# Split of the low-half computation of the transposed probabilities between PE, ScalarE and VectorE, with scores and maxima issued earlier in the attention pipeline

A Trainium2 kernel in raw Bass, reviewed for correctness before it was run.

## The reference

~~~python
import numpy as np
import jax
import jax.numpy as jnp
def _softmax(x, axis=-1):
    return jax.nn.softmax(x, axis=axis)
def _gelu(x):
    return jax.nn.gelu(x, approximate=True)
def _silu(x):
    return jax.nn.silu(x)
def _sigmoid(x):
    return jax.nn.sigmoid(x)
def _layernorm(x, axis=-1, eps=1e-05):
    m = jnp.mean(x, axis=axis, keepdims=True)
    v = jnp.var(x, axis=axis, keepdims=True)
    return (x - m) / jnp.sqrt(v + eps)
def _scatter_add(tgt, idx, src, axis=0):
    return tgt.at[idx].add(src)
def _segment_sum(src, seg, n):
    return jax.ops.segment_sum(src, seg, n)
kernel_name = 'mk_xattn_ffn_d1_seqx_r8_3265c2'
def setup_inputs(seed: int=0):
    np.random.seed(seed)
    _w = jnp.asarray
    def _rec_inputs():
        import jax
        import jax.numpy as jnp
        _rk = jax.random.key(seed)
        x = 7.22e-05 + 1 * jax.random.normal(jax.random.fold_in(_rk, 1), (32, 128, 128), jnp.float32)
        _lenS = 128 - jax.random.randint(jax.random.fold_in(_rk, 7), (32,), 0, max(1, 128 // 4) + 1, jnp.int32)
        _lenS2 = 128 - jax.random.randint(jax.random.fold_in(_rk, 8), (32,), 0, max(1, 128 // 4) + 1, jnp.int32)
        _ctx_1024P = jax.random.normal(jax.random.fold_in(_rk, 11), (32, 16, 128), jnp.float32)
        _ctx_1024c = jax.random.dirichlet(jax.random.fold_in(_rk, 511), 0.3 * jnp.ones((16,), jnp.float32), (32, 128))
        _ctx_1024t = jnp.einsum('bsk,bkd->bsd', _ctx_1024c, _ctx_1024P)
        _ctx_1024t = _ctx_1024t * jax.lax.rsqrt(jnp.mean(jnp.square(_ctx_1024t)) + 1e-12) * 0.953939
        ctx_1024 = 4.13588e-05 + 0.999923 * (_ctx_1024t + 0.3 * jax.random.normal(jax.random.fold_in(_rk, 611), (32, 128, 128), jnp.float32))
        return (x, ctx_1024)
    x, ctx_1024 = _rec_inputs()
    def _L0_xattn_setup():
        import jax, jax.numpy as jnp
        import numpy as np
        D_MODEL = 128
        H = 16
        D_K = D_MODEL // H
        B = 4
        S = 256
        key = jax.random.key(seed)
        ks = jax.random.split(key, 11)
        s = 1.0 / np.sqrt(D_MODEL)
        return {'q': jax.random.normal(ks[0], (B, S, D_MODEL), jnp.float32), 'k': jax.random.normal(ks[1], (B, S, D_MODEL), jnp.float32), 'v': jax.random.normal(ks[2], (B, S, D_MODEL), jnp.float32), 'w_q': jax.random.normal(ks[3], (D_MODEL, D_MODEL), jnp.float32) * s, 'b_q': jnp.zeros((D_MODEL,), jnp.float32), 'w_k': jax.random.normal(ks[4], (D_MODEL, D_MODEL), jnp.float32) * s, 'b_k': jnp.zeros((D_MODEL,), jnp.float32), 'w_v': jax.random.normal(ks[5], (D_MODEL, D_MODEL), jnp.float32) * s, 'b_v': jnp.zeros((D_MODEL,), jnp.float32), 'w_o': jax.random.normal(ks[6], (D_MODEL, D_MODEL), jnp.float32) * s, 'b_o': jnp.zeros((D_MODEL,), jnp.float32)}
    _L0_xattn_all = _L0_xattn_setup()
    _L0_xattn_in = {k: v for k, v in _L0_xattn_all.items() if k in ('w_q', 'b_q', 'w_k', 'b_k', 'w_v', 'b_v', 'w_o', 'b_o')}
    del _L0_xattn_all
    def _L0_ffn_setup():
        import jax, jax.numpy as jnp
        import numpy as np
        B, S, H = (2, 256, 128)
        E, I, K = (8, 512, 2)
        def _moe_forward(x, gate_w, wg, wu, wd):
            b, s, h = x.shape
            x_flat = x.reshape(-1, h)
            logits = x_flat @ gate_w.T
            top_v, top_i = jax.lax.top_k(logits, K)
            probs = jax.nn.softmax(top_v.astype(jnp.float32), axis=-1).astype(logits.dtype)
            one_hot = jax.nn.one_hot(top_i, E, dtype=probs.dtype)
            combine = jnp.einsum('tk,tke->et', probs, one_hot)
            def body(acc, ws):
                wge, wue, wde, we = ws
                hidden = jax.nn.silu(x_flat @ wge.T) * (x_flat @ wue.T)
                return (acc + we[:, None] * (hidden @ wde.T), None)
            out, _ = jax.lax.scan(body, jnp.zeros_like(x_flat), (wg, wu, wd, combine))
            return out.reshape(b, s, h)
        key = jax.random.key(seed)
        ks = jax.random.split(key, 5)
        scale_h = 1.0 / np.sqrt(H)
        scale_i = 1.0 / np.sqrt(I)
        x = jax.random.normal(ks[0], (B, S, H), dtype=jnp.float32)
        gate_w = jax.random.normal(ks[1], (E, H), dtype=jnp.float32) * scale_h
        wg = jax.random.normal(ks[2], (E, I, H), dtype=jnp.float32) * scale_h
        wu = jax.random.normal(ks[3], (E, I, H), dtype=jnp.float32) * scale_h
        wd = jax.random.normal(ks[4], (E, H, I), dtype=jnp.float32) * scale_i
        return {'x': x, 'gate_w': gate_w, 'wg': wg, 'wu': wu, 'wd': wd}
    _L0_ffn_all = _L0_ffn_setup()
    _L0_ffn_in = {k: v for k, v in _L0_ffn_all.items() if k in ('gate_w', 'wg', 'wu', 'wd')}
    del _L0_ffn_all
    return {'x': x, 'ctx_1024': ctx_1024, 'L0_xattn_w_q': _L0_xattn_in['w_q'], 'L0_xattn_b_q': _L0_xattn_in['b_q'], 'L0_xattn_w_k': _L0_xattn_in['w_k'], 'L0_xattn_b_k': _L0_xattn_in['b_k'], 'L0_xattn_w_v': _L0_xattn_in['w_v'], 'L0_xattn_b_v': _L0_xattn_in['b_v'], 'L0_xattn_w_o': _L0_xattn_in['w_o'], 'L0_xattn_b_o': _L0_xattn_in['b_o'], 'L0_ffn_gate_w': _L0_ffn_in['gate_w'], 'L0_ffn_wg': _L0_ffn_in['wg'], 'L0_ffn_wu': _L0_ffn_in['wu'], 'L0_ffn_wd': _L0_ffn_in['wd']}
def reference(x, ctx_1024, L0_xattn_w_q, L0_xattn_b_q, L0_xattn_w_k, L0_xattn_b_k, L0_xattn_w_v, L0_xattn_b_v, L0_xattn_w_o, L0_xattn_b_o, L0_ffn_gate_w, L0_ffn_wg, L0_ffn_wu, L0_ffn_wd):
    import jax
    import jax.numpy as jnp
    def _L0_xattn_ref(q, k, v, w_q, b_q, w_k, b_k, w_v, b_v, w_o, b_o):
        import jax, jax.numpy as jnp
        import numpy as np
        D_MODEL = 128
        H = 16
        D_K = D_MODEL // H
        B = 4
        S = 256
        Bq, Sq, _ = q.shape
        query = q @ w_q.T + b_q
        key_ = k @ w_k.T + b_k
        value = v @ w_v.T + b_v
        query = query.reshape(Bq, Sq, H, D_K).transpose(0, 2, 1, 3)
        key_ = key_.reshape(Bq, Sq, H, D_K).transpose(0, 2, 1, 3)
        value = value.reshape(Bq, Sq, H, D_K).transpose(0, 2, 1, 3)
        scale = 1.0 / jnp.sqrt(jnp.asarray(D_K, query.dtype))
        scores = jnp.einsum('bhqd,bhkd->bhqk', query, key_) * scale
        causal = jnp.tril(jnp.ones((Sq, Sq), bool))
        scores = jnp.where(causal[None, None], scores, -jnp.inf)
        attn = jax.nn.softmax(scores, axis=-1)
        x = jnp.einsum('bhqk,bhkd->bhqd', attn, value)
        x = x.transpose(0, 2, 1, 3).reshape(Bq, Sq, H * D_K)
        return x @ w_o.T + b_o
    def _L0_ffn_ref(x, gate_w, wg, wu, wd):
        import jax, jax.numpy as jnp
        import numpy as np
        B, S, H = (2, 256, 128)
        E, I, K = (8, 512, 2)
        def _moe_forward(x, gate_w, wg, wu, wd):
            b, s, h = x.shape
            x_flat = x.reshape(-1, h)
            logits = x_flat @ gate_w.T
            top_v, top_i = jax.lax.top_k(logits, K)
            probs = jax.nn.softmax(top_v.astype(jnp.float32), axis=-1).astype(logits.dtype)
            one_hot = jax.nn.one_hot(top_i, E, dtype=probs.dtype)
            combine = jnp.einsum('tk,tke->et', probs, one_hot)
            def body(acc, ws):
                wge, wue, wde, we = ws
                hidden = jax.nn.silu(x_flat @ wge.T) * (x_flat @ wue.T)
                return (acc + we[:, None] * (hidden @ wde.T), None)
            out, _ = jax.lax.scan(body, jnp.zeros_like(x_flat), (wg, wu, wd, combine))
            return out.reshape(b, s, h)
        return _moe_forward(x, gate_w, wg, wu, wd)
    x = x + _L0_xattn_ref(_layernorm(x, axis=-1), ctx_1024, ctx_1024, L0_xattn_w_q, L0_xattn_b_q, L0_xattn_w_k, L0_xattn_b_k, L0_xattn_w_v, L0_xattn_b_v, L0_xattn_w_o, L0_xattn_b_o)
    x = x + _L0_ffn_ref(_layernorm(x, axis=-1), L0_ffn_gate_w, L0_ffn_wg, L0_ffn_wu, L0_ffn_wd)
    return x
_drawn_inputs = setup_inputs
def setup_inputs(seed=0):
    import zlib
    import numpy as np
    out = dict(_drawn_inputs(seed))
    spreads = {'L0_xattn_b_q': (0.0, 0.1),
     'L0_xattn_b_k': (0.0, 0.1),
     'L0_xattn_b_v': (0.0, 0.1),
     'L0_xattn_b_o': (0.0, 0.1)}
    factors = {}
    for name, (base, spread) in spreads.items():
        noise = np.random.default_rng([zlib.crc32(name.encode()), seed]).standard_normal(out[name].shape)
        drawn = base * np.exp(spread * noise) if base else spread * noise
        out[name] = jnp.asarray(drawn.astype(out[name].dtype))
    for name, factor in factors.items():
        out[name] = (out[name] * factor).astype(out[name].dtype)
    return out
~~~

## The kernel before

This version passed the check below.

Parts that the change does not touch are left out, as marked.

~~~python
import concourse.bass as bass
from concourse import mybir
from contextlib import ExitStack
F32 = mybir.dt.float32
F16 = mybir.dt.float16
BF16 = mybir.dt.bfloat16
I32 = mybir.dt.int32
U32 = mybir.dt.uint32
ALU = mybir.AluOpType
ACT = mybir.ActivationFunctionType
AX_X = mybir.AxisListType.X
P = 128
NB = 32
H = 16
DK = P // H
HG = 4
HU = H // 2
E = 8
FF = 512
FC = FF // P
T = NB * P
GB = 4
NG = NB // GB
GT = GB * P
EPS = 1e-5
WSCALE = 64.0
VSCALE = 16.0
PSCALE = 1024.0
VW = 2 * (DK + 1)
TW = 256
NT = 2 * T // TW + E - 1
REG = T + TW
DUMP = E * REG
RW = P + 4
MAGIC = 0x5F3759DF
NPAIR = NB // 2
SM, SMALL = {}, 0
# ... lines 38 to 40 left out
def settle(eng, semaphore, count, spare):
    eng.wait_ge(semaphore, count)
    if not isinstance(count, int):
        eng.sem_inc(spare, 1)
def after(eng, semaphore, count):
    if not (isinstance(count, int) and count <= 0):
        eng.wait_ge(semaphore, count)
def on(n, low, high):
    return n is None or low <= n < high
def build(nc, a, out):
    with ExitStack() as ctx:
        def sb(name, shape, dt=F32):
            return ctx.enter_context(nc.sbuf_tensor(name, shape, dt))
        def sem(name):
            return ctx.enter_context(nc.semaphore(name))
        x = sb("x", [P, NB, P])
        qc = sb("qc", [P, HG, T], F16)
        kc = sb("kc", [P, HG, T], F16)
        v1 = sb("v1", [P, NB, H, 2 * (DK + 1)], F16)
        kexp = sb("kexp", [P, 2, HG, 4, P], F16)
        wgh = sb("wgh", [P, E, FF], F16)
        wgl = sb("wgl", [P, E, FF], F16)
        wuh = sb("wuh", [P, E, FF], F16)
        wul = sb("wul", [P, E, FF], F16)
        wd = sb("wd", [P, E, FC, P])
        stage = sb("stage", [P, 1024])
        ctxT = sb("ctxT", [P, 2, GT])
        wq = sb("wq", [P, P])
        wk = sb("wk", [P, P])
        wv = sb("wv", [P, P])
        wo = sb("wo", [P, P])
        bias = sb("bias", [P, 4])
        bqs = sb("bqs", [P, 1])
        bob = sb("bob", [P, P])
        gate = sb("gate", [P, E])
        identf = sb("identf", [P, P])
        maskf = sb("maskf", [P, P])
        upperf = sb("upperf", [P, P])
        identb = sb("identb", [P, P], BF16)
        upperb = sb("upperb", [P, P], BF16)
        onesb = sb("onesb", [P, P], BF16)
        mask4 = sb("mask4", [P, 4, P], BF16)
        sel8 = sb("sel8", [P, HU, P], BF16)
        stackq = sb("stackq", [P, 2, HG, P], F16)
        stackk = sb("stackk", [P, 2, HG, P], F16)
        ones = sb("ones", [P, P])
        small = sb("small", [P, SMALL])
        stats = sb("stats", [P, NB, 6])
        mv = sb("mv", [P, NB, 2])
        rstd = sb("rstd", [P, NB])
        sd = sb("sd", [P, NB])
        nr = sb("nr", [P, NB])
        eps = sb("eps", [P, 1])
        xn = sb("xn", [P, GB, P])
        xnT = sb("xnT", [P, GT])
        hi = sb("hi", [P, 2, GT], F16)
        lo = sb("lo", [P, 2, GT], F16)
        negm = sb("negm", [P, 2, HU])
        negmT = sb("negmT", [P, P], BF16)
# ... lines 100 to 159 left out
        S = ctx.enter_context(nc.psum_tensor("S", [P, 4, 512], F32))
        PT = ctx.enter_context(nc.psum_tensor("PT", [P, 2, 512], F32))
        M0 = ctx.enter_context(nc.psum_tensor("M0", [P, 512], F32))
        M1 = ctx.enter_context(nc.psum_tensor("M1", [P, 512], F32))
        RANK, LOGI = 400, 432
        slots = nc.dram_tensor("slots", [DUMP + TW, RW], F32, kind="Internal").ap()
        ys = nc.dram_tensor("ys", [2 * T + TW, P], F32, kind="Internal").ap()
        (s_w, s_c, s_x, s_set, s_setp, s_setq, s_wraw, s_wd, s_wsc, s_wconv) = [sem(n) for n in (
            "weights_in", "consts_in", "x_in", "setup_dve", "setup_pe", "setup_pool",
            "ffn_raw_in", "wd_in", "ffn_split_chain", "ffn_split")]
        s_ctx = [sem("ctx_in_0"), sem("ctx_in_1")]
        (s_st, s_rt, s_xn, s_xnT, s_xnTc, s_kv, s_q, s_hi, s_lo, s_v, s_vl, s_stk, s_stka, s_stkv) = [sem(n) for n in (
            "ln_chain", "root_ready", "xn_ready", "xnT_psum", "xnT_copied", "kv_psum", "q_psum", "hi_ready",
            "lo_ready", "v_high", "v_low", "stacked_psum", "stacked_act", "stacked_dve")]
        s_spare_pool, s_spare_dve = sem("spare_pool"), sem("spare_dve")
        s_kx = [sem("kexp_in_0"), sem("kexp_in_1")]
        (s_sc, s_nm, s_mT, s_mTc, s_sh, s_pr, s_pT, s_pTa, s_pTv, s_pv, s_rs, s_no, s_oT, s_oTc, s_pj,
         s_x2) = [sem(n) for n in (
            "scores_psum", "negmax_ready", "maxT_psum", "maxT_copied", "shifted", "probs_ready",
            "probsT_psum", "probsT_high", "probsT_low", "pv_psum", "rsum_ready", "attn_normed", "oT_psum",
            "oT_copied", "proj_psum", "x2_ready")]
        (s_ra, s_seed, s_nw, s_rows, s_tq, s_rTc, s_lg, s_lgc, s_mx, s_top, s_hotc, s_hot, s_ed, s_rw, s_rk, s_rkc,
         s_pp, s_pos, s_padr, s_zero) = [sem(n) for n in (
            "ln2_chain", "seed_ready", "newton_chain", "rows_ready", "xn2T_psum", "xn2T_copied", "logits_psum",
            "logits_copied", "top_values", "top_ready", "choice_chain", "chosen_ready", "top_exp", "weights_chain",
            "rank_psum", "rank_copied", "position_chain", "positions_ready", "pad_tile_ready", "tok_ready")]
        s_scat = [sem("scattered_0"), sem("scattered_1")]
        (s_tt, s_tot, s_tab, s_padw, s_dump) = [sem(n) for n in (
            "totals_psum", "table_chain", "table_ready", "padding_stored", "dump_stored")]
        s_xt = [sem(f"tile_in_{i}") for i in range(4)]
        (s_tT, s_th, s_tl, s_g, s_u, s_sg, s_h, s_y, s_yw, s_out) = [sem(n) for n in (
            "tileT_psum", "tile_high", "tile_low", "gate_psum", "up_psum", "silu_ready", "hidden_ready", "y_psum",
            "y_weighted", "out_stored")]
        s_add = [sem(f"outputs_scattered_{i}") for i in range(4)]
        s_yin = [sem(f"results_in_{i}") for i in range(4)]
# ... lines 195 to 199 left out
        SCORE_SCALE = float(DK) ** -0.5
        @block.sync
        def _(sp):
            for i in range(2):
                sp.dma_start(x[:, 8 * i:8 * i + 8, :], xf[:, 8 * i:8 * i + 8, :]).then_inc(s_x, 16)
            for t, n in ((wq, "wqT"), (wk, "wkT"), (wv, "wvT"), (wo, "woT"), (bias, "bias"), (gate, "gateT")):
                sp.dma_start(t[:], a[n]).then_inc(s_w, 16)
            for t, n in ((identf, "ident"), (maskf, "mask"), (upperf, "upper"), (small, "small")):
                sp.dma_start(t[:], a[n]).then_inc(s_c, 16)
            sp.dma_start(stackf.rearrange("p a g m -> p (a g m)"), a["stackq"]).then_inc(s_c, 16)
# ... lines 210 to 228 left out
            def pair(h, n):
                if on(n, 0, NPAIR - 1):
                    sp.wait_ge(s_sc, h * 4 + 2)
                    expand(h * 2 + 2, 0)
                if on(n, 0, NPAIR - 1):
                    sp.wait_ge(s_sc, h * 4 + 4)
                    expand(h * 2 + 3, 1)
            expand(0, 0)
# ... lines 237 to 276 left out
        def _(pool):
# ... lines 278 to 292 left out
            for w in range(8):
# ... lines 294 to 299 left out
                st = stage[:].rearrange("p (e f) -> p e f", e=2)
                pool.tensor_scalar(st, st, WSCALE, None, ALU.mult).then_inc(s_wsc, 1)
                pool.wait_ge(s_wsc, 3 * w + 1)
                pool.tensor_copy(hi_w, st).then_inc(s_wsc, 1)
                pool.wait_ge(s_wsc, 3 * w + 2)
                pool.tensor_tensor(lo_w, st, hi_w, ALU.subtract).then_inc(s_wsc, 1)
            def pair(h, par, n):
                if on(n, 2, NPAIR + 2):
# ... lines 308 to 311 left out
                    for k in range(3):
                        pool.tensor_tensor(t2[:], src, src, ALU.mult).then_inc(s_nw, 1)
                        pool.wait_ge(s_nw, c + (4 * k + 1))
                        pool.tensor_tensor(t2[:], t2[:], var2[:], ALU.mult).then_inc(s_nw, 1)
                        settle(pool, s_nw, c + (4 * k + 2), s_spare_pool)
                        pool.tensor_scalar(t2[:], t2[:], -0.5, 1.5, ALU.mult, ALU.add).then_inc(s_nw, 1)
                        pool.wait_ge(s_nw, c + (4 * k + 3))
                        pool.tensor_tensor(y2[:], src, t2[:], ALU.mult).then_inc(s_nw, 1)
                        pool.wait_ge(s_nw, c + (4 * k + 4))
                        src = y2[:]
# ... lines 322 to 329 left out
                if on(n, 2, NPAIR + 2):
# ... lines 331 to 336 left out
                    pool.tensor_tensor(cen, x[:, bass.ds(q * 2, 2), :], mv2[:, :, 0:1].to_broadcast([P, 2, P]),
                                       ALU.subtract).then_inc(s_nw, 1)
                    pool.wait_ge(s_nw, c + 13)
                    pool.tensor_tensor(rows[:, par, :, 0, 0:P], cen, y2[:].unsqueeze(2).to_broadcast([P, 2, P]),
                                       ALU.mult).then_inc(s_nw, 1)
                    settle(pool, s_nw, c + 14, s_spare_pool)
                    pool.tensor_copy(rows[:, par, :, 1, 0:P], rows[:, par, :, 0, 0:P])
# ... lines 344 to 382 left out
        def _(pe):
            pe.wait_ge(s_w, 96)
            pe.wait_ge(s_set, 1)
            pe.matmul(M0[:, 0:P], bob[:], wo[:], start=True, stop=True).then_inc(s_setp, 1)
            pe.wait_ge(s_c, 96)
            pe.wait_ge(s_set, 2)
            pe.wait_ge(s_setq, 2)
            pe.matmul(M0[:, 0:P], ones[:], maskf[:], start=True, stop=True).then_inc(s_setp, 1)
            pe.wait_ge(s_set, 3)
            def project(i, h, k):
# ... lines 393 to 405 left out
                pe.wait_ge(s_xnTc, i + 1)
                pe.matmul(PT[:, 1, :], wq[:], xnT[:], start=True, stop=True).then_inc(s_q, 1)
                for w, st in ((0, stackk), (1, stackq)):
                    pe.wait_ge(s_lo, i * 2 + w + 1)
                    for g in range(HG):
                        drained = s_stka if g % 2 == 0 else s_stkv
                        after(pe, drained, i * 4 if w == 0 else i * 4 + g // 2 + 1)
                        pe.matmul(S[:, g, :], st[:, 0, g, :], hi[:, w, :], start=True, stop=False)
                        pe.matmul(S[:, g, :], st[:, 1, g, :], lo[:, w, :], start=False, stop=True).then_inc(s_stk, 1)
            project(0, 0, 0)
            project(1, 0, 1)
# ... lines 417 to 422 left out
            pe.wait_ge(s_lo, 2 * NG)
            def scores(h, s):
                b, g, u = h * 2 + s // 2, s % 2, h * 4 + s
                if g == 0:
                    pe.wait_ge(s_kx[s // 2 % 2], h * 64 + 64 if s < 4 else h * 64 + 128)
                after(pe, s_pr, u - 1)
                for k in range(2):
                    hg = 2 * g + k
                    bank = S[:, 2 * g + k, :]
                    pe.matmul(bank, identb[:], mask4[:].rearrange("p h k -> p (h k)"), start=True, stop=False)
                    mm = pe.matmul(bank, qc[:, hg, bass.ds(b * P, P)],
                                   kexp[:, s // 2 % 2, hg, :, :].rearrange("p s k -> p (s k)"), start=False, stop=True)
                mm.then_inc(s_sc, 1)
            def logits(h):
                pe.wait_ge(s_rTc, h - 2)
                for j in range(2):
                    mm = pe.matmul(M1[:, LOGI + j * E:LOGI + j * E + E], rT[:, j * P:j * P + P], gate[:],
                                   start=True, stop=True)
                mm.then_inc(s_lg, 1)
            def rank(h, ring):
                pe.wait_ge(s_hot, h - 2)
                for j in range(2):
                    dst = M1[:, RANK + j * E:RANK + j * E + E]
                    pe.matmul(dst, onesb[:], sums[:, ring], start=True, stop=False)
                    if j:
                        pe.matmul(dst, onesb[:], chosen[:, ring, 0, :], start=False, stop=False)
                    mm = pe.matmul(dst, upperb[:], chosen[:, ring, j, :], start=False, stop=True)
                mm.then_inc(s_rk, 1)
            def turn_maxima(g, u):
                pe.wait_ge(s_nm, u + 1)
                pe.transpose(M1[0:HU, 256:256 + P], negm[:, g, :], identf[:]).then_inc(s_mT, 1)
            def shift(g, u):
                pe.wait_ge(s_mTc, u + 1)
                for k in range(2):
                    mm = pe.matmul(S[:, 2 * g + k, :], negmT[:],
                                   sel8[:, 4 * k:4 * k + 4, :].rearrange("p h k -> p (h k)"),
                                   start=False, stop=True, skip_group_check=True)
                mm.then_inc(s_sh, 1)
            def turn(g, u):
                pe.wait_ge(s_pr, u + 1)
                for k in range(2):
                    after(pe, s_pTv, u * 2 + (k - 1))
                    for hd in range(4):
                        mm = pe.transpose(PT[:, k, hd * P:hd * P + P], pr[:, g, 4 * k + hd, :], identf[:])
                    mm.then_inc(s_pT, 1)
            def pv(b, g, u):
                pe.wait_ge(s_pTa, u * 2 + 2)
                pe.wait_ge(s_pTv, u * 2 + 2)
                for hd in range(HU):
                    dst = M1[:, hd * VW:(hd + 1) * VW]
                    vh = v1[:, bass.ds(b, 1), HU * g + hd, :].rearrange("p a d -> p (a d)")
                    pe.matmul(dst, prh[:, g, hd, :], vh, start=True, stop=False)
                    mm = pe.matmul(dst, prl[:, g, hd, :], vh, start=False, stop=True)
                mm.then_inc(s_pv, 1)
            def pair(h, n, par):
                for s in range(4):
                    g, u = s % 2, h * 4 + s
                    nu = None if n is None else 4 * n + s
                    nb = None if n is None else 2 * n + s // 2 - 2
                    b = h * 2 + (s // 2 - 2)
                    after(pe, s_no, u - 3 if n is None else min(4 * n + s - 3, 2 * NB))
                    if on(nu, 0, 4 * NPAIR):
                        turn_maxima(g, u)
                    if s == 1 and on(n, 3, NPAIR + 3):
                        logits(h)
                    if s == 3 and on(n, 3, NPAIR + 3):
                        rank(h, 1 - par)
                    if on(nu, 0, 4 * NPAIR):
                        shift(g, u)
                    if g == 1 and on(nb, 0, NB):
                        pe.wait_ge(s_oTc, b + 1)
                        pe.matmul(M0[:, P:2 * P], identf[:], bob[:], start=True, stop=False)
                        pe.matmul(M0[:, P:2 * P], oT, wo[:], start=False, stop=True).then_inc(s_pj, 1)
                    if on(nu, 0, 4 * NPAIR - 1):
                        scores(h, s + 1)
                    if on(n, 3, NPAIR + 3) and g == 1:
                        pe.wait_ge(s_lgc if s == 1 else s_rkc, h - 2)
                    if on(nu, 2, 4 * NPAIR + 2):
                        after(pe, s_no, u - 2)
                        pv(h * 2 + s // 2 - 1, g, u - 2)
                    if g == 0 and on(nb, 0, NB):
                        pe.wait_ge(s_no, b * 2 + 2)
                        after(pe, s_x2, b)
                        if s == 0 and on(n, 3, NPAIR + 3):
                            pe.wait_ge(s_rTc, h - 2)
                        pe.transpose(M0[:, 0:P], o[:, s // 2 % 2, :], identf[:]).then_inc(s_oT, 1)
                    if on(nu, 0, 4 * NPAIR):
                        turn(g, u)
                    if s == 3 and on(n, 2, NPAIR + 2):
                        pe.wait_ge(s_rows, h - 1)
                        after(pe, s_rTc, h - 2)
                        pe.wait_ge(s_x2, h * 2 if n is None else min(2 * n, NB))
                        for j in range(2):
                            mm = pe.transpose(M0[:, (2 + j) * P:(3 + j) * P], rows[:, par, j, 0, 0:P], identf[:])
                        mm.then_inc(s_tq, 1)
            scores(0, 0)
            for n in range(4):
                pair(n, n, n % 2)
# ... lines 521 to 526 left out
            pe.wait_ge(s_hot, NPAIR)
            pe.matmul(M1[:, 0:E], onesb[:], sums[:, NPAIR % 2], start=True, stop=True).then_inc(s_tt, 1)
            pe.wait_ge(s_wsc, 24)
            pe.wait_ge(s_wd, 16)
# ... lines 531 to 552 left out
            def down(j, par):
# ... lines 554 to 562 left out
                mm.then_inc(s_y, 1)
            def tile(j, r, c1, last=False, first=False):
                par = r % 2
                e = pe.value_load(eidi[0:1, bass.ds(j, 1)], min_val=0, max_val=E - 1)
# ... lines 567 to 584 left out
        def _(act):
# ... lines 586 to 589 left out
            with act.Fori(0, NG) as i:
                act.wait_ge(s_kv, i + 1)
                act.activation(hi[:, 0, :], M0[:], ACT.Identity, bias=bias[:, 1:2]).then_inc(s_hi, 1)
                act.activation(v1[:, bass.ds(i * GB, GB), :, 0:DK],
                               M1[:].rearrange("p (b h d) -> p b h d", b=GB, h=H), ACT.Identity, scale=VSCALE).then_inc(s_v, 1)
                act.wait_ge(s_xnT, i + 1)
                act.activation(xnT[:], PT[:, 0, :], ACT.Identity).then_inc(s_xnTc, 1)
                act.wait_ge(s_q, i + 1)
                act.activation(hi[:, 1, :], PT[:, 1, :], ACT.Identity, bias=bqs[:, 0:1]).then_inc(s_hi, 1)
                for w, dst in ((0, kc), (1, qc)):
                    for g in (0, 2):
                        act.wait_ge(s_stk, i * 8 + 4 * w + g + 1)
                        act.activation(dst[:, g, bass.ds(i * GT, GT)], S[:, g, :], ACT.Identity).then_inc(s_stka, 1)
            def pair(h, n):
                if on(n, 3, NPAIR + 3):
                    act.wait_ge(s_tq, h - 2)
                    act.wait_ge(s_x2, h * 2 - 2 if n is None else min(2 * n - 2, NB))
                    act.activation(rT, M0[:, 2 * P:4 * P], ACT.Identity).then_inc(s_rTc, 1)
                for s in range(4):
                    g, u = s % 2, h * 4 + s
                    nu = None if n is None else 4 * n + s
                    if on(nu, 1, 4 * NPAIR + 1):
                        after(act, s_pv, u - 2)
                        for k in range(2):
                            act.wait_ge(s_pT, u * 2 + (k - 1))
                            act.activation(prh[:, 1 - g, 4 * k:4 * k + 4, :].rearrange("p h q -> p (h q)"), PT[:, k, :],
                                           ACT.Identity, scale=PSCALE).then_inc(s_pTa, 1)
                    if on(nu, 0, 4 * NPAIR):
                        act.wait_ge(s_sh, u + 1)
                        after(act, s_pT, u * 2 - 2)
                        act.activation(pr[:, g, :, :].rearrange("p (k h) c -> p k (h c)", k=2), S[:, 2 * g:2 * g + 2, :],
                                       ACT.Exp).then_inc(s_pr, 1)
                    nb = None if n is None else 2 * n + s // 2 - 2
                    if g == 0 and on(nb, 0, NB):
                        act.wait_ge(s_oT, h * 2 + (s // 2 - 1))
                        act.activation(oT, M0[:, 0:P], ACT.Identity).then_inc(s_oTc, 1)
                    if s == 2 and on(n, 3, NPAIR + 3):
                        act.wait_ge(s_top, h - 2)
                        act.activation(edif[:], dif[:], ACT.Exp).then_inc(s_ed, 1)
            for n in range(4):
                pair(n, n)
            with act.Fori(4, NPAIR - 1) as h:
                pair(h, None)
            for n in range(NPAIR - 1, NPAIR + 3):
                pair(n, n)
            def tile_high(j, par):
                act.wait_ge(s_tT, j + 1)
                after(act, s_u, j * 2 - 2)
                act.activation(xth[:, par], (M0 if par == 0 else M1)[:, 0:TW], ACT.Identity).then_inc(s_th, 1)
            def silu(j, hf):
                act.wait_ge(s_g, j * 2 + (hf + 1))
                after(act, s_h, j * 2 + (hf - 1))
                act.activation(sg[:, hf, :], S[:, hf, :], ACT.Silu, scale=1.0 / WSCALE).then_inc(s_sg, 1)
            def weigh(j, ring, par, left):
                act.wait_ge(s_y, j + 1)
                after(act, s_add[(ring + 2) % 4], left)
                for h in range(2):
                    ins = act.activation(yw[:, par, h, :], PT[:, par, h * P:h * P + P], ACT.Copy,
                                         scale=xt[:, ring, h, P + 1:P + 2])
                ins.then_inc(s_yw, 1)
            def tile(j, r, left, first=False, last=False):
                silu(j, 0)
                if not last:
# ... lines 653 to 657 left out
            for j in range(4):
                tile(j, j, 32 if j == 3 else 0, first=j == 0)
            with act.Fori(1, NT // 4) as h:
                for r in range(4):
                    tile(h * 4 + r, r, h * 32 + (32 if r == 3 else 0))
            for j in range(NT // 4 * 4, NT):
                tile(j, j % 4, 32 * ((j - 3) // 4 + 1), last=j == NT - 1)
            weigh(NT - 1, (NT - 1) % 4, (NT - 1) % 2, 32 * ((NT - 3) // 4 + 1))
        @block.vector
        def _(dve):
            dve.wait_ge(s_w, 96)
            dve.wait_ge(s_c, 96)
            dve.wait_ge(s_setq, 2)
            dve.tensor_scalar(bob[:], ones[:], bias[:, 2:3], None, ALU.mult).then_inc(s_set, 1)
            dve.tensor_copy(identb[:], identf[:])
            dve.tensor_copy(upperb[:], upperf[:])
            dve.tensor_copy(onesb[:], ones[:])
            for h in range(4):
                dve.tensor_copy(mask4[:, h, :], maskf[:])
            dve.tensor_copy(stackq[:], stackf)
            dve.tensor_copy(stackk[:], stackkf)
            for h in range(HU):
                dve.tensor_scalar(sel8[:, h, :], ones[:], identf[:, h:h + 1], None, ALU.mult)
            dve.tensor_scalar(bqs[:], bias[:, 0:1], SCORE_SCALE, None, ALU.mult)
            dve.tensor_scalar(wq[:], wq[:], SCORE_SCALE, None, ALU.mult).then_inc(s_st, 1)
            dve.wait_ge(s_st, 1)
            dve.wait_ge(s_setp, 1)
            dve.tensor_copy(bob[:], M0[:, 0:P])
            dve.tensor_scalar(maskf[:], identf[:], bias[:, 3:4], None, ALU.mult).then_inc(s_set, 1)
            dve.wait_ge(s_setp, 2)
            dve.wait_ge(s_set, 2)
# ... lines 689 to 705 left out
            dve.wait_ge(s_st, c0 + 2)
            dve.tensor_tensor(nr[:], nr[:], rstd[:], ALU.mult).then_inc(s_st, 1)
            dve.wait_ge(s_st, c0 + 3)
            dve.tensor_tensor(nr[:], nr[:], rstd[:], ALU.mult).then_inc(s_st, 1)
            dve.wait_ge(s_st, c0 + 4)
            dve.tensor_scalar(nr[:], nr[:], -0.5, 1.5, ALU.mult, ALU.add).then_inc(s_st, 1)
            dve.wait_ge(s_st, c0 + 5)
            dve.tensor_tensor(rstd[:], rstd[:], nr[:], ALU.mult).then_inc(s_st, 1)
            dve.wait_ge(s_st, c0 + 6)
            def project(i):
# ... lines 716 to 721 left out
                dve.wait_ge(s_hi, i * 2 + 1)
                dve.scalar_tensor_tensor(lo[:, 0, :], M0[:], bias[:, 1:2], hi[:, 0, :], ALU.add, ALU.subtract).then_inc(s_lo, 1)
                dve.wait_ge(s_v, i + 1)
                dve.scalar_tensor_tensor(v1[:, bass.ds(i * GB, GB), :, DK + 1:2 * DK + 1],
                                         M1[:].rearrange("p (b h d) -> p b h d", b=GB, h=H), VSCALE,
                                         v1[:, bass.ds(i * GB, GB), :, 0:DK], ALU.mult, ALU.subtract).then_inc(s_vl, 1)
                dve.wait_ge(s_hi, i * 2 + 2)
                dve.scalar_tensor_tensor(lo[:, 1, :], PT[:, 1, :], bqs[:, 0:1], hi[:, 1, :], ALU.add, ALU.subtract).then_inc(s_lo, 1)
                for w, dst in ((0, kc), (1, qc)):
                    for g in (1, 3):
# ... lines 732 to 734 left out
            with dve.Fori(1, NG) as i:
                project(i)
            def maxima(g, u):
                dve.wait_ge(s_sc, u + 1)
                dve.tensor_reduce(negm[:, g, :], S[:, 2 * g:2 * g + 2, :].rearrange("p k (h c) -> p (k h) c", h=4),
                                  AX_X, ALU.max, negate=True).then_inc(s_nm, 1)
            def norm(g, b2, u):
                dve.wait_ge(s_pv, u + 1)
                po = M1[:, 0:HU * VW].rearrange("p (h d) -> p h d", h=HU)
                dve.reciprocal(rsum[:, g, :], po[:, :, DK])
                dve.tensor_reduce(osum[:, g], M1[:, 0:HU * VW].rearrange("p (h a d) -> p h d a", h=HU, a=2)[:, :, 0:DK, :],
                                  AX_X, ALU.add).then_inc(s_rs, 1)
                dve.wait_ge(s_rs, u + 1)
                dve.tensor_tensor(o[:, b2, g * 64:g * 64 + 64].rearrange("p (h d) -> p h d", h=HU), osum[:, g],
                                  rsum[:, g, :].unsqueeze(2).to_broadcast([P, HU, DK]), ALU.mult).then_inc(s_no, 1)
            def pair(h, n, par):
                for s in range(4):
                    g, u = s % 2, h * 4 + s
                    nu = None if n is None else 4 * n + s
                    if g == 1 and on(n, 3, NPAIR + 3):
                        dve.wait_ge(s_lg if s == 1 else s_rk, h - 2)
                    if on(nu, 0, 4 * NPAIR):
                        dve.wait_ge(s_mT, u + 1)
                        after(dve, s_sh, u)
                        dve.tensor_copy(negmT[0:HU, :], M1[0:HU, 256:256 + P]).then_inc(s_mTc, 1)
                    if s == 1 and on(n, 3, NPAIR + 3):
                        dve.tensor_copy(lg[:].rearrange("p b e -> p (b e)"), M1[:, LOGI:LOGI + 2 * E]).then_inc(s_lgc, 1)
                    if s == 3 and on(n, 3, NPAIR + 3):
                        dve.tensor_tensor(posf[:], M1[:, RANK:RANK + 2 * E].rearrange("p (b e) -> p b e", b=2),
                                          c_reg.unsqueeze(1).to_broadcast([P, 2, E]), ALU.add).then_inc(s_rkc, 1)
                    if on(nu, 3, 4 * NPAIR + 3):
                        after(dve, s_oT, h * 2 + ((s - 3) // 2 - 1))
                        norm(1 - g, (s - 3) // 2 % 2, u - 3)
                    if on(nu, 1, 4 * NPAIR + 1):
                        after(dve, s_pv, u - 2)
                        for k in range(2):
                            dve.wait_ge(s_pTa, u * 2 + (k - 1))
                            dve.scalar_tensor_tensor(prl[:, 1 - g, 4 * k:4 * k + 4, :].rearrange("p h q -> p (h q)"),
                                                     PT[:, k, :], PSCALE,
                                                     prh[:, 1 - g, 4 * k:4 * k + 4, :].rearrange("p h q -> p (h q)"),
                                                     ALU.mult, ALU.subtract).then_inc(s_pTv, 1)
                    b = h * 2 + (s // 2 - 2)
                    nb = None if n is None else 2 * n + s // 2 - 2
                    if g == 1 and on(nb, 0, NB):
                        xb = x[:, bass.ds(b, 1), :].rearrange("p a d -> p (a d)")
                        dve.wait_ge(s_pj, b + 1)
                        dve.tensor_tensor(xb, M0[:, P:2 * P], xb, ALU.add).then_inc(s_x2, 1)
                    if s == 0 and on(n, 2, NPAIR + 2):
                        q = h - 2
                        after(dve, s_rows, q)
                        dve.wait_ge(s_x2, h * 2 - 2)
                        for j in range(2):
                            ins = dve.bn_stats(st2[:, j, :], x[:, bass.ds(q * 2 + j, 1), :].rearrange("p a d -> p (a d)"))
                        ins.then_inc(s_ra, 1)
                        settle(dve, s_ra, q * 4 + 1, s_spare_dve)
                        for j in range(2):
# ... lines 791 to 798 left out
                        dve.tensor_scalar(seed[:].bitcast(I32), seed[:].bitcast(I32), -1.0, float(MAGIC),
                                          ALU.mult, ALU.add).then_inc(s_seed, 1)
                    if s == 1 and on(n, 3, NPAIR + 3):
                        q = h - 3
# ... lines 803 to 809 left out
                        ins.then_inc(s_mx, 1)
                        dve.tensor_tensor(dif[:], top[:, :, 1], top[:, :, 0], ALU.subtract)
                        dve.wait_ge(s_mx, q * 2 + 2)
                        dve.tensor_tensor(hot[:], topi[:, :, 0:2].rearrange("p b k -> p k b").unsqueeze(3).to_broadcast([P, 2, 2, E]),
                                          c_iota.unsqueeze(1).unsqueeze(1).to_broadcast([P, 2, 2, E]), ALU.is_equal).then_inc(s_top, 1)
                    if s == 3 and on(n, 3, NPAIR + 3):
# ... lines 816 to 818 left out
                        dve.wait_ge(s_rw, q * 2 + 1)
                        w1 = rows[:, ring, :, 0, P + 1]
                        w2 = rows[:, ring, :, 1, P + 1]
                        dve.reciprocal(w1, den[:]).then_inc(s_rw, 1)
                        dve.wait_ge(s_rkc, q + 1)
                        for k in range(2):
                            ins = dve.tensor_tensor(prod[:, k, :], hot[:, k].rearrange("p b e -> p (b e)"),
                                                    posf[:].rearrange("p b e -> p (b e)"), ALU.mult)
                        ins.then_inc(s_pp, 1)
                        dve.wait_ge(s_rw, q * 2 + 2)
                        dve.tensor_tensor(w2, edif[:], w1, ALU.mult)
                        dve.wait_ge(s_pp, q * 2 + 1)
                        dve.tensor_reduce(posk[:], prod[:].rearrange("p k (b e) -> p k b e", b=2), AX_X, ALU.add).then_inc(s_pp, 1)
                        dve.wait_ge(s_pp, q * 2 + 2)
                        dve.tensor_copy(posi[:, ring], posk[:]).then_inc(s_pos, 1)
                    if on(nu, 0, 4 * NPAIR - 1):
                        maxima(1 - g, u + 1)
            maxima(0, 0)
            for n in range(4):
                pair(n, n, n % 2)
            with dve.Fori(2, (NPAIR - 2) // 2) as hh:
                pair(hh * 2, None, 0)
                pair(hh * 2 + 1, None, 1)
            for n in range(NPAIR - 2, NPAIR + 3):
                pair(n, n, n % 2)
            chain = [0]
            def link(ins):
                chain[0] += 1
                ins.then_inc(s_tot, 1)
                dve.wait_ge(s_tot, chain[0])
            dve.wait_ge(s_tt, 1)
            link(dve.tensor_copy(tot, M1[:, 0:E]))
            link(dve.tensor_scalar(toti, tot, float(TW - 1), None, ALU.add))
            link(dve.tensor_scalar(toti, toti, TW.bit_length() - 1, None, ALU.arith_shift_right))
            link(dve.tensor_copy(tiles, toti))
            link(dve.tensor_tensor(tri, c_tri.rearrange("p (e f) -> p e f", e=E), tiles.unsqueeze(1).to_broadcast([P, E, E]), ALU.mult))
            link(dve.tensor_reduce(ends, tri, AX_X, ALU.add))
            link(dve.tensor_scalar(step, tiles, -float(TW), float(REG), ALU.mult, ALU.add))
            link(dve.tensor_scalar(gw[:, :, 0], c_row, 1.0 / TW, None, ALU.mult))
            link(dve.tensor_tensor(ge, gw[:, :, 0:1].to_broadcast([P, NT, E]), ends.unsqueeze(1).to_broadcast([P, NT, E]), ALU.is_ge))
            link(dve.tensor_tensor(gw, ge, step.unsqueeze(1).to_broadcast([P, NT, E]), ALU.mult))
            link(dve.tensor_reduce(eidf, ge, AX_X, ALU.add))
            link(dve.tensor_reduce(srcf, gw, AX_X, ALU.add))
# ... lines 862 to 865 left out
            def tile_low(j, par):
                dve.wait_ge(s_th, j + 1)
                dve.tensor_tensor(xtl[:, par], (M0 if par == 0 else M1)[:, 0:TW], xth[:, par], ALU.subtract).then_inc(s_tl, 1)
            def hidden(j, hf, par):
                dve.wait_ge(s_sg, j * 2 + (hf + 1))
                dve.wait_ge(s_u, j * 2 + (hf + 1))
                after(dve, s_y, j - 1)
                dve.scalar_tensor_tensor(hid[:, 2 * par + hf, :, :].rearrange("p c t -> p (c t)"), S[:, 2 + hf, :],
                                         1.0 / WSCALE, sg[:, hf, :], ALU.mult, ALU.mult).then_inc(s_h, 1)
            def tile(j, r, last=False):
                hidden(j, 0, r % 2)
                if not last:
# ... lines 878 to 895 left out
_NAMES = ["x", "ctxT", "wqT", "wkT", "wvT", "woT", "bias", "gateT", "wgT", "wuT", "wdT",
          "ident", "mask", "upper", "small", "stackq", "stackk"]
def kernel(x, ctx_1024, L0_xattn_w_q, L0_xattn_b_q, L0_xattn_w_k, L0_xattn_b_k, L0_xattn_w_v, L0_xattn_b_v,
# ... lines 899 to 934 left out
    aps = {n: nc.dram_tensor(f"in_{n}", arrays[n].shape, mybir.dt.from_np(arrays[n].dtype), kind="ExternalInput").ap()
           for n in _NAMES}
    out = nc.dram_tensor("out_0", (NB, P, P), F32, kind="ExternalOutput").ap()
# ... lines 938 to 941 left out
~~~

## The change

The change relieves VectorE in the attention loop, where it formed the low fp16 half of all eight transposed probability heads per unit. For heads 4 to 7, PE now subtracts the high half inside PSUM through a matmul with a scaled negative identity (`nident`, -1/PSCALE). ScalarE then scales the remainder into `prl`, and VectorE keeps heads 0 to 3. The next unit's scores are issued before the current shift and its maxima are taken earlier, so that the engines overlap more.

~~~diff
--- before.py
+++ after.py
@@ -76,8 +76,9 @@
         identf = sb("identf", [P, P])
         maskf = sb("maskf", [P, P])
         upperf = sb("upperf", [P, P])
         identb = sb("identb", [P, P], BF16)
+        nident = sb("nident", [P, P], F16)
         upperb = sb("upperb", [P, P], BF16)
         onesb = sb("onesb", [P, P], BF16)
         mask4 = sb("mask4", [P, 4, P], BF16)
         sel8 = sb("sel8", [P, HU, P], BF16)
@@ -172,12 +173,12 @@
             "ln_chain", "root_ready", "xn_ready", "xnT_psum", "xnT_copied", "kv_psum", "q_psum", "hi_ready",
             "lo_ready", "v_high", "v_low", "stacked_psum", "stacked_act", "stacked_dve")]
         s_spare_pool, s_spare_dve = sem("spare_pool"), sem("spare_dve")
         s_kx = [sem("kexp_in_0"), sem("kexp_in_1")]
-        (s_sc, s_nm, s_mT, s_mTc, s_sh, s_pr, s_pT, s_pTa, s_pTv, s_pv, s_rs, s_no, s_oT, s_oTc, s_pj,
+        (s_sc, s_nm, s_mT, s_mTc, s_sh, s_pr, s_pT, s_pTa, s_sub, s_pl1, s_pTv, s_pv, s_rs, s_no, s_oT, s_oTc, s_pj,
          s_x2) = [sem(n) for n in (
             "scores_psum", "negmax_ready", "maxT_psum", "maxT_copied", "shifted", "probs_ready",
-            "probsT_psum", "probsT_high", "probsT_low", "pv_psum", "rsum_ready", "attn_normed", "oT_psum",
+            "probsT_psum", "probsT_high", "probsT_rest", "probsT_low_act", "probsT_low_dve", "pv_psum", "rsum_ready", "attn_normed", "oT_psum",
             "oT_copied", "proj_psum", "x2_ready")]
         (s_ra, s_seed, s_nw, s_rows, s_tq, s_rTc, s_lg, s_lgc, s_mx, s_top, s_hotc, s_hot, s_ed, s_rw, s_rk, s_rkc,
          s_pp, s_pos, s_padr, s_zero) = [sem(n) for n in (
             "ln2_chain", "seed_ready", "newton_chain", "rows_ready", "xn2T_psum", "xn2T_copied", "logits_psum",
@@ -460,15 +461,19 @@
                 mm.then_inc(s_sh, 1)
             def turn(g, u):
                 pe.wait_ge(s_pr, u + 1)
                 for k in range(2):
-                    after(pe, s_pTv, u * 2 + (k - 1))
+                    after(pe, (s_pTv, s_pl1)[k], u)
                     for hd in range(4):
                         mm = pe.transpose(PT[:, k, hd * P:hd * P + P], pr[:, g, 4 * k + hd, :], identf[:])
                     mm.then_inc(s_pT, 1)
+            def rest(g, u):
+                pe.wait_ge(s_pTa, u * 2 + 2)
+                pe.matmul(PT[:, 1, :], nident[:], prh[:, g, 4:8, :].rearrange("p h q -> p (h q)"),
+                          start=False, stop=True, skip_group_check=True).then_inc(s_sub, 1)
             def pv(b, g, u):
-                pe.wait_ge(s_pTa, u * 2 + 2)
-                pe.wait_ge(s_pTv, u * 2 + 2)
+                pe.wait_ge(s_pTv, u + 1)
+                pe.wait_ge(s_pl1, u + 1)
                 for hd in range(HU):
                     dst = M1[:, hd * VW:(hd + 1) * VW]
                     vh = v1[:, bass.ds(b, 1), HU * g + hd, :].rearrange("p a d -> p (a d)")
                     pe.matmul(dst, prh[:, g, hd, :], vh, start=True, stop=False)
@@ -486,16 +491,18 @@
                     if s == 1 and on(n, 3, NPAIR + 3):
                         logits(h)
                     if s == 3 and on(n, 3, NPAIR + 3):
                         rank(h, 1 - par)
+                    if on(nu, 0, 4 * NPAIR - 1):
+                        scores(h, s + 1)
                     if on(nu, 0, 4 * NPAIR):
                         shift(g, u)
+                    if on(nu, 1, 4 * NPAIR + 1):
+                        rest(1 - g, u - 1)
                     if g == 1 and on(nb, 0, NB):
                         pe.wait_ge(s_oTc, b + 1)
                         pe.matmul(M0[:, P:2 * P], identf[:], bob[:], start=True, stop=False)
                         pe.matmul(M0[:, P:2 * P], oT, wo[:], start=False, stop=True).then_inc(s_pj, 1)
-                    if on(nu, 0, 4 * NPAIR - 1):
-                        scores(h, s + 1)
                     if on(n, 3, NPAIR + 3) and g == 1:
                         pe.wait_ge(s_lgc if s == 1 else s_rkc, h - 2)
                     if on(nu, 2, 4 * NPAIR + 2):
                         after(pe, s_no, u - 2)
@@ -618,8 +625,12 @@
                         act.wait_ge(s_sh, u + 1)
                         after(act, s_pT, u * 2 - 2)
                         act.activation(pr[:, g, :, :].rearrange("p (k h) c -> p k (h c)", k=2), S[:, 2 * g:2 * g + 2, :],
                                        ACT.Exp).then_inc(s_pr, 1)
+                    if on(nu, 1, 4 * NPAIR + 1):
+                        act.wait_ge(s_sub, u)
+                        act.activation(prl[:, 1 - g, 4:8, :].rearrange("p h q -> p (h q)"), PT[:, 1, :],
+                                       ACT.Identity, scale=PSCALE).then_inc(s_pl1, 1)
                     nb = None if n is None else 2 * n + s // 2 - 2
                     if g == 0 and on(nb, 0, NB):
                         act.wait_ge(s_oT, h * 2 + (s // 2 - 1))
                         act.activation(oT, M0[:, 0:P], ACT.Identity).then_inc(s_oTc, 1)
@@ -669,8 +680,9 @@
             dve.wait_ge(s_c, 96)
             dve.wait_ge(s_setq, 2)
             dve.tensor_scalar(bob[:], ones[:], bias[:, 2:3], None, ALU.mult).then_inc(s_set, 1)
             dve.tensor_copy(identb[:], identf[:])
+            dve.tensor_scalar(nident[:], identf[:], -1.0 / PSCALE, None, ALU.mult)
             dve.tensor_copy(upperb[:], upperf[:])
             dve.tensor_copy(onesb[:], ones[:])
             for h in range(4):
                 dve.tensor_copy(mask4[:, h, :], maskf[:])
@@ -766,14 +778,14 @@
                         after(dve, s_oT, h * 2 + ((s - 3) // 2 - 1))
                         norm(1 - g, (s - 3) // 2 % 2, u - 3)
                     if on(nu, 1, 4 * NPAIR + 1):
                         after(dve, s_pv, u - 2)
-                        for k in range(2):
-                            dve.wait_ge(s_pTa, u * 2 + (k - 1))
-                            dve.scalar_tensor_tensor(prl[:, 1 - g, 4 * k:4 * k + 4, :].rearrange("p h q -> p (h q)"),
-                                                     PT[:, k, :], PSCALE,
-                                                     prh[:, 1 - g, 4 * k:4 * k + 4, :].rearrange("p h q -> p (h q)"),
-                                                     ALU.mult, ALU.subtract).then_inc(s_pTv, 1)
+                        dve.wait_ge(s_pTa, u * 2 - 1)
+                        dve.scalar_tensor_tensor(prl[:, 1 - g, 0:4, :].rearrange("p h q -> p (h q)"), PT[:, 0, :], PSCALE,
+                                                 prh[:, 1 - g, 0:4, :].rearrange("p h q -> p (h q)"),
+                                                 ALU.mult, ALU.subtract).then_inc(s_pTv, 1)
+                    if on(nu, 0, 4 * NPAIR - 1):
+                        maxima(1 - g, u + 1)
                     b = h * 2 + (s // 2 - 2)
                     nb = None if n is None else 2 * n + s // 2 - 2
                     if g == 1 and on(nb, 0, NB):
                         xb = x[:, bass.ds(b, 1), :].rearrange("p a d -> p (a d)")
@@ -830,10 +842,8 @@
                         dve.wait_ge(s_pp, q * 2 + 1)
                         dve.tensor_reduce(posk[:], prod[:].rearrange("p k (b e) -> p k b e", b=2), AX_X, ALU.add).then_inc(s_pp, 1)
                         dve.wait_ge(s_pp, q * 2 + 2)
                         dve.tensor_copy(posi[:, ring], posk[:]).then_inc(s_pos, 1)
-                    if on(nu, 0, 4 * NPAIR - 1):
-                        maxima(1 - g, u + 1)
             maxima(0, 0)
             for n in range(4):
                 pair(n, n, n % 2)
             with dve.Fori(2, (NPAIR - 2) // 2) as hh:
~~~

## The check

The check is the build for the chip, then a run in the instruction-level simulator with its race detector on. The run must end, and the outputs must be finite and agree with the reference within bounds. The ways it can end:

A. it passes
B. a data race: two accesses to the same memory (SBUF, PSUM or DRAM) that nothing orders, a PSUM bank conflict among them
C. a semaphore race: a wait that different increments can meet, or an increment or clear that is not ordered with a wait and can change what the wait sees
D. deadlock or hang: instructions wait on each other for ever, whether the build finds the cycle, the simulator stops, or the run times out
E. NaN or inf turns up in an output or on the way
F. wrong values: finite, but they differ from the reference by more than the check allows
G. a read of memory that was never written or still holds another tile's data, or an access out of bounds
H. the build refuses the kernel: no space, an operand or instruction that the hardware rules do not allow, or a check of the builder such as low-precision accumulation
I. the chip stops the program with an error

## The review, before the run

**PSUM accumulation in `PT[:, 1, :]` (least trusted).** `rest` issues one 512-column matmul with `start=False` and expects the bank to hold the four transposed heads.

- Those heads come from four instructions in `turn`: `pe.transpose(PT[:, k, hd * P:hd * P + P], ...)`. Each must start its own group: the bank is reused every unit, and the previous version got correct fp32 transposes out of it.
- The Trainium skill ("PSUM — Partial Sum Buffer") says a starting write clears the written-bits of the whole 2 KiB bank in the quadrants it touches, then sets only its own columns. The data stays. An fp32 transpose does set its own bits.
- After hd=0..3, columns 0:384 hold the right data with clear bits. Only columns 384:512 have bits set.
- `rest` therefore overwrites columns 0:384 with -prh/1024 and subtracts only in 384:512. `skip_group_check=True` silences the group check but does not change the bits.

`shift` uses the same idiom safely, because the first `scores` matmul into each S bank covers all 512 columns with `start=True`. Nothing accumulated onto `PT` after the transposes before this change, so the earlier pass says nothing about it.

Working the numbers for heads 4, 5 and 6 of a unit:
- ScalarE computes `prl` = 1024 * (-prh/1024) = -prh. This is exact, since the scale is a power of two.
- `pv` adds prh·v and then prl·v into the same columns, which gives exactly 0, the ones column `DK` included.
- `norm` runs `dve.reciprocal(rsum[:, g, :], po[:, :, DK])` on 0, which gives inf. `osum` is 0, and 0 * inf is NaN in `o`.
- Projection spreads the NaN over every feature of `x`.

Head 7 is correct. The fault appears at the first unit.

**Orderings checked and found sound.**
- PT bank 1: `turn(u-1)`, then the ScalarE high copy (`s_pT` 2u), then `rest` (`s_pTa` 2u), then the ScalarE low copy (`s_sub` u), then `turn(u)` k=1 (`s_pl1` u). VectorE no longer touches this bank here.
- PT bank 0: the high copy, then VectorE at `s_pTa` 2u-1, then `turn(u)` k=0 at `s_pTv` u.
- `pv(u-2)` waits for `s_pTv` and `s_pl1` at u-1. These imply both high halves: VectorE waited on the first, and ScalarE wrote the second before the low one.
- `prl` reuse: ScalarE and VectorE both wait for `s_pv` u-2, which covers `pv(u-3)` on the same slot.
- Counts: `rest`, the ScalarE low copy and the VectorE low copy each run for steps 1 to 64, giving 64 increments. The last `pv` waits for 64 on both, which also protects later use of `PT` by the FFN.
- S banks: the moved `scores(u+1)` still waits for `s_pr` u, so exp(u-1) has finished reading the same banks.
- M1 traffic keeps its `s_mTc`, `s_lgc`, `s_rkc` and `s_no` waits.

**Deadlock.** In step u, PE issues scores(u+1), which needs exp(u-1) and, for even u+1, the `kexp` load behind `s_kx`. The earlier VectorE maxima(u+1) therefore does not wait on later PE work. ScalarE's `s_sub` wait follows exp(u), and PE's `rest` precedes `turn(u)`. ScalarE's oT copy waits on a transpose that PE issues before `turn(u)`. No cycle was found.

**Build and setup.** `nident` costs 256 bytes per partition, and -2^-10 is a normal fp16 value. It is written among the setup operations beside `identb` and is covered by the same later `s_set` increments. Two more semaphores bring the visible count to about 97. The fp16 operand dtypes match.

**Numerics.** Had all 512 columns accumulated, the residual would be as good as VectorE's. The risk is in the written-bits, not in the precision.

The remaining doubt is whether the simulator applies the bank-wide clear to transposes.

Chances: A 17%, B 4%, C 2%, D 4%, E 60%, F 7%, G 2%, H 3%, I 1%.

Forecast: E

## The result

The version produced NaN or inf.

~~~text
NonfiniteError: rsum has 3072 nonfinite elements, 37.5%
~~~

## The repair

A later version passed the same check. Against the failing version:

~~~diff
--- before.py
+++ after.py
@@ -458,19 +458,20 @@
                     mm = pe.matmul(S[:, 2 * g + k, :], negmT[:],
                                    sel8[:, 4 * k:4 * k + 4, :].rearrange("p h k -> p (h k)"),
                                    start=False, stop=True, skip_group_check=True)
                 mm.then_inc(s_sh, 1)
             def turn(g, u):
                 pe.wait_ge(s_pr, u + 1)
                 for k in range(2):
                     after(pe, (s_pTv, s_pl1)[k], u)
                     for hd in range(4):
-                        mm = pe.transpose(PT[:, k, hd * P:hd * P + P], pr[:, g, 4 * k + hd, :], identf[:])
+                        mm = pe.matmul(PT[:, k, hd * P:hd * P + P], pr[:, g, 4 * k + hd, :], identf[:],
+                                       start=(hd == 0), stop=True, is_transpose=True, skip_group_check=True)
                     mm.then_inc(s_pT, 1)
             def rest(g, u):
                 pe.wait_ge(s_pTa, u * 2 + 2)
                 pe.matmul(PT[:, 1, :], nident[:], prh[:, g, 4:8, :].rearrange("p h q -> p (h q)"),
                           start=False, stop=True, skip_group_check=True).then_inc(s_sub, 1)
             def pv(b, g, u):
                 pe.wait_ge(s_pTv, u + 1)
                 pe.wait_ge(s_pl1, u + 1)
                 for hd in range(HU):
~~~

## Why

**The fault.** `turn` fills each PT bank with four separate transposes, `pe.transpose(PT[:, k, hd * P:hd * P + P], ...)`. `rest` then adds a 512-column product onto the whole of bank k=1: `pe.matmul(PT[:, 1, :], nident[:], ..., start=False, stop=True, skip_group_check=True)`. That add works only where the written-bits are still set.

Each `pe.transpose` behaves as the start of its own group. The `pe.transpose` definition is not printed. But the bank is refilled every unit and the earlier version read correct values from it, so the transposes must overwrite. The repair, which takes the start away from hd = 1..3, agrees with this.

A start clears the bits of the whole 2 KiB bank in the quadrants written and leaves the data alone. For bank k=1 the events are:

1. hd=0 clears the bank, writes columns 0:128 and sets their bits (head 4).
2. hd=1 clears the bank again and sets 128:256 (head 5). The bits of 0:128 are now clear.
3. hd=2 does the same for 256:384 (head 6).
4. hd=3 does the same for 384:512 (head 7). Only these bits remain set.
5. ScalarE copies the high half `prh`, correctly, since the data is intact.
6. `rest` overwrites 0:384 with -prh/1024 and subtracts only in 384:512.

ScalarE's second copy then has `scale=PSCALE`, so for heads 4, 5 and 6 `prl` = 1024 × (-prh/1024) = -prh. `pv` adds prh·vh and prl·vh into one group, and the two cancel. The row-sum column `DK` becomes 0, and `dve.reciprocal(rsum[:, g, :], po[:, :, DK])` gives inf.

**The message.** Three heads of eight is 3/8, exactly the reported 37.5% of `rsum`. This share fits a failure of heads 4 to 6, with head 7 and the VectorE heads 0 to 3 sound, though the message does not name the heads. The run was reported at `rsum`, so the NaN that 0 × inf would put in `o` was not shown.

**The repair.** `start=(hd == 0)` is the cure. hd=0 clears the bank once. hd=1..3 then find their columns' bits clear, so they overwrite the previous unit's data and set their own bits. When `rest` runs, all 512 columns are set and the subtraction reaches every head. `is_transpose=True` on `pe.matmul` keeps the operation a transpose while exposing the flag. `skip_group_check=True` does not change the bits. It probably lets a write without a start pass the group check, though no run isolates it.

The same edit on k=0 is not needed for the fault: VectorE and ScalarE only read that bank, and nothing in the attention loop accumulates onto it after the transposes. The moved `scores` and `maxima`, the new semaphores, `nident` and the ScalarE copy are unchanged by the repair, and the repaired version passed with them.

**Not settled.** 3072 of 8192 does not fit the 128 × 2 × 8 = 2048 elements that the visible slices of `rsum` suggest. The broadcast read in `norm`, `rsum[:, g, :].unsqueeze(2).to_broadcast([P, HU, DK])`, would fit (128 × 8 × 8 = 8192, and three heads of it 3072). The unit at which the tool stopped is not given. The dtype of `pr` is left out as well. An fp32 `pr` fits the fp32 `identf` and `PT`, and also fits the surviving bits of head 7.

## On a chip

The fault would do harm on trn2. The Trainium skill, page "PSUM — Partial Sum Buffer", reports as measured that a starting write clears the bits of the whole bank in its quadrants, that an fp32 transpose sets its own bits, and that a mistake of this kind gives wrong results with no error. The same three heads would then cancel to a zero row sum; no chip run is shown.

## The review in hindsight

The review named the fault and the letter. The deciding step was to follow the bits, not the data, through the four transposes: "After hd=0..3, columns 0:384 hold the right data with clear bits. Only columns 384:512 have bits set." From there it worked out prl = -prh, a zero sum and an inf from the reciprocal into `rsum`. The result bears out both the place and the share of heads.

Two moves kept it from stopping early. It compared `rest` with `shift`, which uses the same flags, and found the difference: each S bank is covered by one 512-column starting matmul, while PT is covered by four. It also noted that nothing had accumulated onto `PT` after the transposes before this change, so the earlier pass proved nothing here.

The start flag inside `pe.transpose` was inferred from the reuse of the bank, which was sound. The doubt it left, whether the simulator applies the bank-wide clear to transposes, is answered by the 3/8 and the repair. The message names `rsum` alone, so it does not show the spread of NaN through the projection. No real flaw is visible.

## What to carry to other kernels

When a change first accumulates onto a PSUM bank that was filled in pieces, replay the written-bits write by write: each starting write clears the bits of the whole bank in its quadrants, so where every piece starts and all write the same quadrants, only the last piece can still be added to. Correct data read from the bank before says nothing about its bits. Cover the bank with one starting write, or start only the first piece, and then check that the pieces take disjoint columns and that the first one touches every quadrant the later ones write. Check the element size too: a PE transpose of 1- or 2-byte elements clears the bank's bits whatever its flag, so this cure does not serve there. Do not take a skipped group check as permission from the hardware. A nonfinite share that is a simple fraction of heads or columns helps to find which pieces lost their bits.
